# A change to a kernel

A Trainium2 kernel in raw Bass. Each change is traced through the code before it is run; then its result is given, and at the end why.

## The inputs

The reference program's inputs, by name, type and shape:

~~~text
L0_attn_x: float32 [4, 512, 128]
L0_attn_Wq: float32 [128, 128]
L0_attn_bq: float32 [128]
L0_attn_Wk: float32 [128, 128]
L0_attn_bk: float32 [128]
L0_attn_Wv: float32 [128, 128]
L0_attn_bv: float32 [128]
L0_attn_Wo: float32 [128, 128]
L0_attn_bo: float32 [128]
L0_ffn_W_r: float32 [128, 128]
L0_ffn_W_k: float32 [128, 128]
L0_ffn_W_v: float32 [128, 128]
L0_ffn_mu_r: float32 [128]
L0_ffn_mu_k: float32 [128]
L0_c: float32 [4, 128]
L0_wmod: float32 [128, 768]
~~~

## The kernel

This version passes the check below. Parts that the changes do not touch are left out, as marked.

~~~python
import struct
from contextlib import ExitStack
import concourse.bass as bass
from concourse import mybir
F32 = mybir.dt.float32
BF16 = mybir.dt.bfloat16
ACT = mybir.ActivationFunctionType
ALU = mybir.AluOpType
AX = mybir.AxisListType
P = 128
EPS = 1e-5
GATE_FLOOR = 0.25
MASKED = -1e30
ONES = struct.unpack("<f", struct.pack("<I", 0x3F803F80))[0]
def adaln_block(nc, x, Wq, bq, Wk, bk, Wv, bv, Wo, bo, W_r, W_k, W_v, mu_r, mu_k, c, wmod, out):
    B, S, E = x.shape
    D = 8
    NT = S // P
    BLK = 64
    NB = S // BLK
    REACH = P // BLK
    WIN = 2 * REACH + 1
    PAIRS = E // D // 2
    GP = 4
    NG = PAIRS // GP
    NGROUPS = B * NG
    STEPS = NGROUPS * NB
    PARTS = 3
    PRODUCTS = [(0, 0), (0, 1), (0, 2), (1, 0), (1, 1), (2, 0)]
    MAX_ROW = len(PRODUCTS)
    VW = 32
    RING = 4
    LAG = 1
    UNITS = GP * NB // 2
    WARM = 20, 7, 5, 42
    WARM_BETWEEN = 2
    WARM_ROWS = 3
    OPENING = UNITS - 1
    CAUGHT_UP = [[(UNITS - 1, UNITS), (UNITS + 1,)], [(UNITS + 2,), (UNITS + 3,)], [(UNITS + 6,), (UNITS + 7,)]]
    BETWEEN = UNITS + 4, UNITS + 5
    assert E == P and S % P == 0 and NG * GP == PAIRS and GP * VW == P
    STATS, DEVIATION, NORMAL, NORMAL_END, TURN, Q, K, V, Q_END, K_END = range(10)
    PREPARE_AT = {2: [9, 11, 12, 13, 14, 15, 16, 17, 17, 18], 3: [15, 16, 19, 20, 22, 23, 24, 25, 26, 27]}
    (COLUMNS, SPREAD, SIZE, FLOOR, SPREAD_END, SIZE_END, FLOOR_END, BIAS, TURN_WEIGHTS, GATED, FOLD, FOLD_END) = range(12)
    GATES_AT = [2, 3, 4, 5, 6, 7, 8, 9, 9, 15, 28, 29]
    OUT_TURN, OUT, STATS2, DEVIATION2, NORMAL2, NORMAL2_END, TURN2, MIX_GATE, MIX_KEY, GATE, KEY, SQUARE, VALUE, SUM = range(14)
    FINISH_AT = {0: [20, 21, 22, 23, 24, 24, 27, 28, 31, 30, 33, 33, 35, 36],
                 1: [36, 37, 38, 39, 40, 40, 43, 44, 47, 46, 49, 49, 52, 53],
                 2: [51, 53, 55, 55, 56, 56, 57, 58, 58, 60, 61, 61, 63, 64]}
    MOVES_AT = {1: [(1, Q, 1), (2, K, 1), (3, Q_END, 1), (4, K_END, 1)],
                2: [(15, Q, 0), (16, K, 0), (18, Q_END, 0), (19, K_END, 0), (20, Q, 1), (21, K, 1), (22, Q_END, 1), (23, K_END, 1)],
                3: [(24, Q, 0), (25, K, 0), (27, Q_END, 0), (28, K_END, 0), (29, Q, 1), (30, K, 1), (31, Q_END, 1), (32, K_END, 1)]}
    COPIES_AT = {2: 9, 3: 23}
    ROWS_FROM = 3 * P
    HALF = NT // 2
    FINISHES = [(0, 0, NT), (1, 0, NT), (2, 0, NT), (3, 0, HALF), (3, HALF, NT)]
    HURRIED = B - 2
    TAIL = [(3, OUT_TURN), (3, OUT), (4, OUT_TURN), (3, STATS2), (3, DEVIATION2), (4, OUT), (4, STATS2), (4, DEVIATION2),
            (3, NORMAL2), (3, TURN2), (4, NORMAL2), (3, GATE), (4, TURN2), (3, KEY), (3, SQUARE), (4, GATE), (4, KEY),
            (4, SQUARE), (3, VALUE), (3, SUM), (4, VALUE), (4, SUM)]
    WARM_END = {(4, OUT): 14, (3, TURN2): 4}
    TILES_TO = [NT, 2 * NT, 3 * NT, 3 * NT + HALF, 4 * NT]
    ctx = ExitStack()
    with ctx:
        def sb(name, shape, dt=F32):
            return ctx.enter_context(nc.sbuf_tensor(name, shape, dt))
        def sem(name):
            return ctx.enter_context(nc.semaphore(name))
        pe, dve, act, pool, sp = nc.tensor, nc.vector, nc.scalar, nc.gpsimd, nc.sync
        xt = sb("xt", [P, B * NT, E])
        w_in = sb("w_in", [P, 7, E])
# ... lines 72 to 125 left out
        ps = ctx.enter_context(nc.psum_tensor("ps", [P, 4, 2, 512], F32))
# ... lines 127 to 134 left out
        MIX, SMALL, COPIES = 4 * 16, 5 * 16, 4 * 16
        MOVES = len(PRODUCTS) * 16
        OUTS = len(FINISHES) * 16
        slot_full = [sem(f"slot_full{n}") for n in range(4)]
        PLACE = {}
# ... lines 140 to 161 left out
        def full(*key):
            slot, bank, count = PLACE[key]
            return slot_full[slot], count
        def bank_of(*key):
            slot, bank, count = PLACE[key]
            return ps[:, slot, bank, :]
        def slot_of(*key):
            return ps[:, PLACE[key][0], :, :]
        def window(i):
            lo, hi = max(i - REACH, 0), min(i + REACH + 1, NB)
            return lo, hi, BLK * (lo - i + REACH), BLK * (hi - i + REACH)
        def group(n):
            return divmod(n, NG)
        def max_units(s, half):
            if s < len(CAUGHT_UP):
                return list(CAUGHT_UP[s][half])
            return [u for u in (UNITS + 4 + 2 * (s - 1) + half,) if u < NGROUPS * UNITS]
        def split_at(s):
            return [(n, h) for n in range(1, NGROUPS) for h in range(2) if s == NB * (n - 1) + 3 + 4 * h]
        def turned_at(s, half):
            return [(n, h) for n, h in split_at(s - 1) if half == ((n, h) == (NGROUPS - 1, 1))]
        def opening_at(q):
            return {2: [TURN], 5: [V], 11: [Q], 12: [K]}.get(q, [])
        def preparing_at(s):
            return [(1, Q_END)] * (s == 0) + [(1, K_END)] * (s == 1) + [(b, stage) for b, steps in PREPARE_AT.items() for stage, at in enumerate(steps) if s == at]
        def moving_at(s):
            return [(b, stage, g) for b, moves in MOVES_AT.items() for at, stage, g in moves if s == at]
        def gating_at(s):
            return [stage for stage, at in enumerate(GATES_AT) if s == at]
        def finishing_at(s):
            return [(f, stage) for f, steps in FINISH_AT.items() for stage, at in enumerate(steps) if s == at]
        def normalised_at(s):
            found = [(n, 0, NT) for n in range(NGROUPS - 1) if s == NB * (n + 1) + 2]
            return found + [(NGROUPS - 1, 0, HALF)] * (s == STEPS - 1)
        def ended_at(s):
            n, i = divmod(s, NB)
            if n == NGROUPS - 1 and i == NB // 2 - 1 + REACH:
                return [(n, 0, HALF)]
            return [(n, HALF if n == NGROUPS - 1 else 0, NT)] * (i == NB - 1)
        FULL_HIGH = slice(1, WIN, WIN - 2), slice(0, 3, 2)
        LOW_HIGH = slice(0, WIN, WIN - 1), slice(1, 3)
        LOW_FULL = slice(0, WIN - 1, WIN - 2), slice(1, 4, 2)
        LOW, HIGH = (slice(0, 1), slice(1, 2)), (slice(WIN - 1, WIN), slice(2, 3))
        def edges(i):
            return HIGH if i < REACH else LOW if i >= NB - REACH else LOW_HIGH
        def words(t):
            return t.rearrange("p a s -> p (a s)").bitcast(F32)
        def first_norm(b):
            if b == 1:
                return mean_var1[:, :, :], rstd1[:, :], xn1[:, :, :]
            return mean_var[:, 0, :, :], rstd[:, 0, :], xn[:, 0, :, :]
        def pe_program():
            held, filled_to, units, spare = {}, [0] * 4, [1], [0]
# ... lines 215 to 222 left out
            def unit(*key):
                slot = units[0] % 3
                units[0] += 1
                return ps[:, slot, :, :], place(key, slot, (0, 1))
            def bank(*key, at=(3, 0), roomy=False):
                slot, n = divmod(spare[0] % 6, 2) if roomy else at
                spare[0] += roomy
                return ps[:, slot, n, :], place(key, slot, (n,))
            def keep_warm(times, to):
                for t in range(times):
                    pe.transpose(to[:, 0:P], identF[:, :], identF[:, :])
            def turn_first(b, at=(3, 0)):
                pe.wait_ge(xn_set, NT * (b + 1))
                to, filled = bank("xnT", b, at=at)
                for t in range(NT):
                    e = pe.transpose(to[:, t * P:(t + 1) * P], first_norm(b)[2][:, t, :], identF[:, :])
                e.then_inc(filled)
            def project(b, k, at=(3, 0)):
                if k == 0:
                    pe.wait_ge(hT_set, b + 1)
# ... lines 243 to 245 left out
                pe.matmul(to, wqk[:, k, :], hT[:, b % 2, :], start=True, stop=True).then_inc(filled)
            def project_v(b, at=(3, 0)):
                if b == 0:
                    pe.wait_ge(v_w_in, 16)
# ... lines 250 to 256 left out
            def prepare(b, stage):
                if stage == TURN:
                    turn_first(b)
                elif stage in (Q, K):
                    project(b, stage - Q, at=(3, 1) if (b, stage) == (1, K) else (3, 0))
                elif stage == V:
                    project_v(b)
# ... lines 264 to 269 left out
            def max_scores(q):
                n, u = divmod(q, UNITS)
                b, g = group(n)
                i2, pp = divmod(u, GP)
                if q == 0:
                    pe.wait_ge(band_set, 6)
                    pe.wait_ge(identB_set, 1)
                if u == 0:
                    pe.wait_ge(q_in[b][g], MOVES)
                    pe.wait_ge(k_in[b][g], MOVES)
                    if b:
                        pe.wait_ge(copied_in[b], COPIES)
                to, filled = unit("max", q)
                if 2 < q < OPENING and not opening_at(q):
                    keep_warm(WARM_BETWEEN, to[:, 0, 3 * P:4 * P])
                for j in range(2):
                    i = 2 * i2 + j
                    for m in range(2):
                        masked_in_place(to, m, j, FULL_HIGH if i == 0 else LOW_FULL if i == NB - 1 else edges(i))
                for j in range(2):
                    i = 2 * i2 + j
                    lo, hi, c0, c1 = window(i)
                    for m in range(2):
                        half_rows = slice(BLK * m, BLK * (m + 1))
                        e = pe.matmul(to[BLK * j:BLK * (j + 1), m, c0:c1],
                                      q_ops[b][half_rows, GP * g + pp, BLK * i:BLK * (i + 1)],
                                      k_ops[b][half_rows, GP * g + pp, BLK * lo:BLK * hi], start=False, stop=True,
                                      skip_group_check=True)
                e.then_inc(filled)
            def turn_maxima(n, h, to):
                pe.wait_ge(parts_set, 2 * n + h + 1)
                return pe.transpose(to[0:2 * PARTS * GP * NB // 4, 0:P // 2].bitcast(BF16),
                                    max_parts[:, h, :, :, :, :].rearrange("p i m c a -> p (i m c a)"), identB[:, :])
            def exp_scores(s, half):
                n, i = divmod(s, NB)
                b, g = group(n)
                lo, hi, c0, c1 = window(i)
                for blk in range(NB // 2):
                    if half == 0 and i == max(2 * blk - REACH, 0):
                        pe.wait_ge(max_in[n][blk], 16)
                to, filled = unit("exp", s, half)
                for j in range(2):
                    for m in range(2):
                        masked_in_place(to, m, j, edges(i))
                for j in range(2):
                    for m in range(2):
                        half_rows = slice(BLK * m, BLK * (m + 1))
                        e = pe.matmul(to[BLK * j:BLK * (j + 1), m, c0:c1],
                                      k_ops[b][half_rows, GP * g + 2 * half + j, BLK * i:BLK * (i + 1)],
                                      q_ops[b][half_rows, GP * g + 2 * half + j, BLK * lo:BLK * hi], start=False, stop=True,
                                      skip_group_check=True)
                for n, h in turned_at(s, half):
                    e = turn_maxima(n, h, to[:, 0, ROWS_FROM:])
                    PLACE["rows", n, h] = PLACE["exp", s, half]
                e.then_inc(filled)
            def weighted_sums(s):
                n, i = divmod(s, NB)
                b, g = group(n)
                lo, hi, c0, c1 = window(i)
                pe.wait_ge(probs_set, 2 * (s + 1))
                if i == 0:
                    if g == 0:
                        pe.wait_ge(v1_set, b + 1)
                        if b == 0:
                            pe.wait_ge(hi_set, 6)
                    if n:
                        pe.wait_ge(sums_out, n)
                if n == NGROUPS - 1 and i == NB // 2 + REACH:
                    pe.wait_ge(sums_out, NGROUPS)
                for pp in range(GP):
                    e = pe.matmul(ps_sum[VW * pp:VW * (pp + 1), BLK * lo:BLK * hi], vals[b][:, i, GP * g + pp, :],
                                  probs[:, s % RING, pp, c0:c1], start=(i == 0), stop=(i == NB - 1),
                                  skip_group_check=True)
                e.then_inc(pv_done)
            def normalise(n, t0, t1):
                pe.wait_ge(sums_out, n + 1 + (t0 > 0))
                to, filled = bank("sums", n, t0, roomy=t0 > 0)
                for t in range(t0, t1):
                    e = pe.transpose(to[:, t * P:(t + 1) * P], sums_T[:, n % 2, t * P:(t + 1) * P], identF[:, :])
                e.then_inc(filled)
            def gate(stage):
                if stage == COLUMNS:
                    pe.wait_ge(wmod_rest_in, 16)
                    to, filled = bank("mod2")
                    for k, j in enumerate((3, 4)):
                        e = pe.matmul(to[:, k * B:(k + 1) * B], wmod_sb[:, j * E:(j + 1) * E], siluT[:, :], start=True, stop=True)
                    e.then_inc(filled)
                elif stage in (SPREAD, SPREAD_END):
                    k = (stage - SPREAD) // (SPREAD_END - SPREAD)
                    to, filled = bank("gates", k)
                    for t in range(2):
                        b = 2 * k + t
                        e = pe.matmul(to[:, t * 2 * E:(t + 1) * 2 * E], siluT[:, b:b + 1].to_broadcast([P, P]),
                                      wmod_sb[:, :].rearrange("p (k e) -> p k e", k=6)[:, 2::3, :], start=True, stop=True)
                    e.then_inc(filled)
                elif stage == TURN_WEIGHTS:
                    pe.wait_ge(mix_in, MIX)
                    to, filled = bank("mixes")
                    for k in range(3):
                        e = pe.transpose(to[:, k * E:(k + 1) * E], w_in[:, 4 + k, :], identF[:, :])
                    e.then_inc(filled)
            def finish(f, stage):
                b, t0, t1 = FINISHES[f]
                if stage == OUT_TURN:
                    pe.wait_ge(o_set, NG * b + NG + (t0 > 0))
                    to, filled = bank("o", f, roomy=b == B - 1)
                    for t in range(t0, t1):
                        e = pe.transpose(to[:, t * P:(t + 1) * P], o_tok[:, t, :], identF[:, :])
                    e.then_inc(filled)
                elif stage == OUT:
                    pe.wait_ge(oT_set, f + 1)
                    if f == 0:
                        pe.wait_ge(gated_set, 2)
                    to, filled = bank("wo", f, roomy=b == B - 1)
                    for t in range(t0, t1):
                        e = pe.matmul(to[:, t * P:(t + 1) * P], o_T[:, t * P:(t + 1) * P], wo_gated[:, b, :],
                                      start=True, stop=True)
                    e.then_inc(filled)
                elif stage == TURN2:
                    pe.wait_ge(xn2_set, TILES_TO[f])
                    to, filled = bank("xn2T", f, roomy=b == B - 1)
                    for t in range(t0, t1):
                        e = pe.transpose(to[:, t * P:(t + 1) * P], xn[:, 1, t, :], identF[:, :])
                    e.then_inc(filled)
                elif stage == GATE:
                    pe.wait_ge(h2_set, f + 1)
                    if f == 0:
                        pe.wait_ge(wT_set, 3)
                    if b < B - 1:
                        pe.wait_ge(mixed_set, 2 * f + 1)
                    else:
                        pe.wait_ge(wT_set, 7)
                    to, filled = bank("r", f, roomy=b == B - 1)
                    for t in range(t0, t1):
                        if b < B - 1:
                            e = pe.matmul(to[:, t * P:(t + 1) * P], mixed[:, 0, t * P:(t + 1) * P], wT[:, 5, :],
                                          start=True, stop=True)
                        for before in range(2 if b == B - 1 else 0):
                            e = pe.matmul(to[:, t * P:(t + 1) * P], h2[:, 1 - before + t * P:1 - before + (t + 1) * P],
                                          wT[:, before, :], start=before == 0, stop=before == 1, skip_group_check=True)
                    e.then_inc(filled)
                elif stage == KEY:
                    if b < B - 1:
                        pe.wait_ge(mixed_set, 2 * f + 2)
                    to, filled = bank("k2", f, roomy=b == B - 1)
                    if b < B - 1:
                        e = pe.matmul(to, wT[:, 6, :], mixed[:, 1, :], start=True, stop=True)
                    for before in range(2 if b == B - 1 else 0):
                        e = pe.matmul(to[:, P * t0:P * t1], wT[:, 2 + before, :], h2[:, 1 - before + P * t0:1 - before + P * t1],
                                      start=before == 0, stop=before == 1)
                    e.then_inc(filled)
                elif stage == VALUE:
                    pe.wait_ge(sq_set, f + 1)
                    to, filled = bank("v2", f, roomy=b == B - 1)
                    for t in range(t0, t1):
                        e = pe.matmul(to[:, t * P:(t + 1) * P], k_sq[:, t * P:(t + 1) * P], wv_gated[:, b, :],
                                      start=True, stop=True)
                    e.then_inc(filled)
# ... lines 428 to 450 left out
            def first_rows(h):
                to, filled = bank("rows", 0, h)
                turn_maxima(0, h, to[:, ROWS_FROM:]).then_inc(filled)
# ... lines 454 to 459 left out
            for s in range(STEPS + LAG):
                if s == REACH:
                    for q in BETWEEN:
                        max_scores(q)
                    pe.wait_ge(rows_out, 2)
                    keep_warm(WARM_ROWS, ps[:, 3, 0, :])
                if s < STEPS:
                    exp_scores(s, 0)
                if s == 1:
                    first_rows(1)
                for q in max_units(s, 0):
                    max_scores(q)
                if s < STEPS:
                    exp_scores(s, 1)
                for b, stage in preparing_at(s):
                    prepare(b, stage)
                for stage in gating_at(s):
                    gate(stage)
                for f, stage in finishing_at(s):
                    finish(f, stage)
                for n, t0, t1 in normalised_at(s):
                    normalise(n, t0, t1)
                for q in max_units(s, 1):
                    max_scores(q)
                if s >= LAG:
                    weighted_sums(s - LAG)
            finish(*TAIL[0])
            normalise(NGROUPS - 1, HALF, NT)
            for f, stage in TAIL[1:]:
                finish(f, stage)
                keep_warm(WARM_END.get((f, stage), 0), ps_sum)
        def act_program():
            def modulated(b):
                if b == 0:
                    act.wait_ge(modT_set, 2)
                elif b >= 2:
                    act.wait_ge(*full("v", b - 2))
                act.wait_ge(*full("xnT", b))
                act.activation(hT[:, b % 2, :], bank_of("xnT", b), ACT.Identity, bias=modT[:, 0, b:b + 1],
                               scale=modT[:, 1, b:b + 1]).then_inc(hT_set)
            def split_first(b, k):
                if k == 0 and b == 0:
                    act.wait_ge(cols_set, 2)
                if k == 0 and b:
                    act.wait_ge(rest_set, 2 * b)
                if k == 0 and b == 1:
                    act.wait_ge(lo_set, 2)
                if k == 0 and b >= 2:
                    for g in range(NG):
                        act.wait_ge(q_in[b - 2][g], MOVES)
# ... lines 510 to 515 left out
            def split_second(b, k):
                act.wait_ge(rest_set, 2 * b + k + 1)
                act.copy(qk_parts_of[b % 2][:, k, 1, :], qk_rest[:, k, :]).then_inc(mid_set)
# ... lines 519 to 526 left out
            def prepare(b, stage):
                if stage == TURN:
                    modulated(b)
                elif stage in (Q, K):
                    split_first(b, stage - Q)
                elif stage == V:
                    values(b)
                elif stage in (Q_END, K_END):
                    split_second(b, stage - Q_END)
            def move_maxima(n, h):
                if n:
                    for blk in (2 * h, 2 * h + 1):
                        act.wait_ge(max_in[n - 1][blk], 16)
                act.wait_ge(*full("rows", n, h))
                act.copy(max_rows[:, h, :], bank_of("rows", n, h)[0:2 * PARTS * GP * NB // 4, ROWS_FROM:ROWS_FROM + P // 2].bitcast(BF16)).then_inc(rows_out)
            def exp_scores(s, half):
                lo, hi, c0, c1 = window(s % NB)
                if s >= RING and half == 0:
                    act.wait_ge(pv_done, s - RING + 1)
                act.wait_ge(*full("exp", s, half))
                act.activation(probs[:, s % RING, half::2, c0:c1], slot_of("exp", s, half)[:, :, c0:c1], ACT.Exp).then_inc(probs_set)
            def sums(n, t0, t1, s):
                if n >= 2:
                    act.wait_ge(*full("sums", n - 2, 0))
                act.wait_ge(pv_done, s + 1)
                act.copy(sums_T[:, n % 2, P * t0:P * t1], ps_sum[:, P * t0:P * t1]).then_inc(sums_out)
            def gate(stage):
                if stage == TURN_WEIGHTS:
                    act.wait_ge(cols_set, 5)
                    act.wait_ge(*full("mixes"))
                    act.copy(wT[:, 4, :], bank_of("mixes")[:, 2 * E:3 * E]).then_inc(wT_set)
                    for k in range(2):
                        act.copy(wT[:, 5 + k, :], bank_of("mixes")[:, k * E:(k + 1) * E]).then_inc(wT_set)
                elif stage in (FOLD, FOLD_END):
                    k = (stage - FOLD) // (FOLD_END - FOLD)
                    act.wait_ge(wT_set, 3)
                    for before in range(2):
                        act.activation(wT[:, 2 * k + before, :], wT[:, 5 + k, :], ACT.Identity,
                                       scale=cols[:, 3 + k + 2 * before:4 + k + 2 * before]).then_inc(wT_set)
            def finish(f, stage):
                b, t0, t1 = FINISHES[f]
                ts, columns = slice(t0, t1), slice(P * t0, P * t1)
                before = min(f - 1, 2)
                if stage == OUT_TURN:
                    if f:
                        act.wait_ge(*full("wo", before))
                    act.wait_ge(*full("o", f))
                    act.activation(o_T[:, columns], bank_of("o", f)[:, columns], ACT.Identity, bias=cols[:, 2:3],
                                   scale=2.0).then_inc(oT_set)
                elif stage == TURN2:
                    if f == 0:
                        act.wait_ge(h2_zero, 1)
                        act.wait_ge(mod2_set, 2)
                    else:
                        act.wait_ge(mixed_set, 2 * min(f, B - 1))
                    act.wait_ge(*full("xn2T", f))
                    act.activation(h2[:, 1 + P * t0:1 + P * t1], bank_of("xn2T", f)[:, columns], ACT.Identity,
                                   bias=modT[:, 2, b:b + 1], scale=modT[:, 3, b:b + 1]).then_inc(h2_set)
                elif stage == GATE:
                    if f:
                        act.wait_ge(y_set, before + 1)
                    act.wait_ge(*full("r", f))
                    act.activation(gate_r[:, ts, :].rearrange("p t e -> p (t e)"), bank_of("r", f)[:, columns], ACT.Tanh,
                                   scale=0.5).then_inc(r_set)
                elif stage == KEY:
                    if f:
                        act.wait_ge(x2_set, before + 1)
                    act.wait_ge(*full("k2", f))
                    act.activation(k_relu[:, columns], bank_of("k2", f)[:, columns], ACT.Relu).then_inc(relu_set)
                elif stage == SQUARE:
                    if f:
                        act.wait_ge(*full("v2", before))
                    act.wait_ge(relu_set, f + 1)
                    act.square(k_sq[:, columns], k_relu[:, columns]).then_inc(sq_set)
# ... lines 601 to 611 left out
            split_first(0, 0)
            split_first(0, 1)
            split_second(0, 0)
            split_second(0, 1)
            values(0)
            act.copy(vals[1][:, :, :, :].rearrange("p i h w -> p (i h w)"),
                     zero_col.to_broadcast([P, NB * PAIRS * VW])).then_inc(vals1_cleared)
            for q in range(OPENING):
                for stage in opening_at(q):
                    prepare(1, stage)
                if q == UNITS // 2:
                    move_maxima(0, 0)
                    place_maxima(act, 0, 0)
            for s in range(STEPS + LAG + 1):
                if s < STEPS:
                    exp_scores(s, 0)
                if s == 1:
                    move_maxima(0, 1)
                    place_maxima(act, 0, 1)
                for n, h in turned_at(s, 0):
                    move_maxima(n, h)
                for n, t0, t1 in ended_at(s - LAG - 1) if s > LAG else []:
                    if t1 == NT:
                        sums(n, t0, t1, s - LAG - 1)
                if s < STEPS:
                    exp_scores(s, 1)
                for n, h in turned_at(s, 1):
                    move_maxima(n, h)
                for b, stage in preparing_at(s):
                    prepare(b, stage)
                for stage in gating_at(s):
                    gate(stage)
                for f, stage in finishing_at(s):
                    finish(f, stage)
            for f, stage in TAIL:
                finish(f, stage)
        def dve_program():
            steps = [0]
            def step(instruction):
                instruction.then_inc(dve_steps)
                steps[0] += 1
            def deviation(source, at, u, mv, made):
                for t, tile in zip(at, source):
                    step(dve.bn_stats(stats[:, u, t, :], xt[:, tile, :]))
                dve.wait_ge(dve_steps, steps[0])
                for t in at:
                    dve.bn_aggr(mv[:, t, :], stats[:, u, t, :]).then_inc(made)
            def first_deviation(b, t0, t1):
# ... lines 660 to 665 left out
                deviation(range(NT * b + t0, NT * b + t1), range(t0, t1), 0, mv, var_set)
            def normal(tiles, at, mv, rs, to, made):
                for t, tile in zip(at, tiles):
                    dve.tensor_scalar(to[:, t, :], xt[:, tile, :], mv[:, t, 0:1], rs[:, t:t + 1],
                                      ALU.subtract, ALU.mult).then_inc(made)
            def first_normal(b):
                dve.wait_ge(rstd_set, b + 1)
                mv, rs, to = first_norm(b)
                normal(range(NT * b, NT * (b + 1)), range(NT), mv, rs, to, xn_set)
            def rest_of(k):
                dve.wait_ge(hi_set, k + 1)
                dve.scalar_tensor_tensor(qk_rest[:, k, :], bank_of("qk", 0, k), cols[:, k:k + 1],
                                         qk_parts_of[0][:, k, 0, :], ALU.add, ALU.subtract).then_inc(rest_set)
            def low_of(k):
                dve.wait_ge(mid_set, k + 1)
                dve.tensor_tensor(qk_parts_of[0][:, k, 2, :], qk_rest[:, k, :], qk_parts_of[0][:, k, 1, :],
                                  ALU.subtract).then_inc(lo_set)
            def values(b):
                dve.wait_ge(v0_set, b + 1)
                dve.tensor_copy(vals[b][BLK:P, :, :, 16:16 + D],
                                bank_of("v", b)[BLK:P, :].rearrange("p (i h d) -> p i h d", i=NB, d=D)).then_inc(v1_set)
            def prepare(b, stage):
                if stage in (STATS, DEVIATION):
                    first_deviation(b, HALF * (stage - STATS), HALF * (stage - STATS + 1))
# ... lines 690 to 701 left out
            def sums(n, t0, t1, s):
                dve.wait_ge(*full("sums", n - 2, 0))
                dve.wait_ge(pv_done, s + 1)
                dve.tensor_copy(sums_T[:, n % 2, P * t0:P * t1], ps_sum[:, P * t0:P * t1]).then_inc(sums_out)
            def normalise(n, t0, t1):
                b, g = group(n)
                ts, nt = slice(t0, t1), t1 - t0
                if n and g == 0:
                    dve.wait_ge(*full("o", b - 1))
                dve.wait_ge(*full("sums", n, t0))
                turned = bank_of("sums", n, t0)[:, P * t0:P * t1].rearrange("p (t h w) -> p t h w", t=nt, w=16)
                step(dve.reciprocal(inv[:, n % 2, ts, :], turned[:, :, :, D]))
                dve.wait_ge(dve_steps, steps[0])
                dst = o_tok[:, ts, :].rearrange("p t (g h d) -> p t g h d", g=NG, d=D)[:, :, g, :, :]
                dve.tensor_tensor(dst, turned[:, :, :, 0:D],
                                  inv[:, n % 2, ts, :].unsqueeze(3).to_broadcast([P, nt, 2 * GP, D]), ALU.mult).then_inc(o_set)
            def gate(stage):
                if stage == COLUMNS:
                    dve.wait_ge(*full("mod2"))
                    made = bank_of("mod2")[:, 0:2 * B].rearrange("p (k b) -> p k b", k=2)
                    dve.tensor_copy(modT[:, 2:3, :], made[:, 0:1, :]).then_inc(mod2_set)
                    dve.tensor_scalar(modT[:, 3:4, :], made[:, 1:2, :], 1.0, None, ALU.add).then_inc(mod2_set)
                elif stage in (SPREAD, SPREAD_END):
                    k = (stage - SPREAD) // (SPREAD_END - SPREAD)
                    dve.wait_ge(*full("gates", k))
                    dve.tensor_scalar(g_sign[:, k, :], bank_of("gates", k), 0.0, 0.5, ALU.is_ge, ALU.subtract).then_inc(g_set)
                elif stage in (SIZE, SIZE_END):
                    k = (stage - SIZE) // (SIZE_END - SIZE)
                    dve.wait_ge(g_set, 2 * k + 1)
                    dve.scalar_tensor_tensor(g_size[:, k, :], g_sign[:, k, :], 2.0, bank_of("gates", k), ALU.mult, ALU.mult).then_inc(g_set)
                elif stage in (FLOOR, FLOOR_END):
                    k = (stage - FLOOR) // (FLOOR_END - FLOOR)
                    dve.wait_ge(g_set, 2 * k + 2)
                    dve.scalar_tensor_tensor(g_size[:, k, :], g_size[:, k, :], GATE_FLOOR, g_sign[:, k, :], ALU.max, ALU.mult).then_inc(gates_set)
            def finish(f, stage):
                b, t0, t1 = FINISHES[f]
                ts, columns = slice(t0, t1), slice(P * t0, P * t1)
                hurried, before = b >= HURRIED, min(f - 1, 2)
                xb = xt[:, NT * b + t0:NT * b + t1, :]
                if stage == OUT:
                    dve.wait_ge(biased, b + 1)
                    dve.wait_ge(*full("wo", f))
                    dve.tensor_tensor(xb, bank_of("wo", f)[:, columns].rearrange("p (t e) -> p t e", e=E), xb,
                                      ALU.add).then_inc(x1_set)
                elif stage == STATS2:
                    if f:
                        dve.wait_ge(rstd2_set, before + 1)
                        dve.wait_ge(xn2_set, TILES_TO[before])
                    dve.wait_ge(x1_set, f + 1)
                    end = t1 if hurried else HALF
                    deviation(range(NT * b + t0, NT * b + end), range(t0, end), 1, mean_var[:, 1, :, :], var2_set)
                elif stage == DEVIATION2 and not hurried:
                    deviation(range(NT * b + HALF, NT * b + t1), range(HALF, t1), 1, mean_var[:, 1, :, :], var2_set)
                elif stage == NORMAL2 and hurried:
                    dve.wait_ge(*full("xn2T", before))
                    dve.wait_ge(rstd2_set, f + 1)
                    normal(range(NT * b + t0, NT * b + t1), range(t0, t1), mean_var[:, 1, :, :], rstd[:, 1, :], xn[:, 1, :, :], xn2_set)
                elif stage == MIX_GATE and b == HURRIED:
                    dve.wait_ge(*full("v2", f - 1))
                    dve.wait_ge(h2_set, f + 1)
                    dve.tensor_tensor(h2_diff[:, :], h2[:, 0:S], h2[:, 1:1 + S], ALU.subtract).then_inc(diff_set)
                    dve.wait_ge(*full("k2", f - 1))
                    dve.wait_ge(diff_set, f + 1)
                    for k in range(2):
                        dve.scalar_tensor_tensor(mixed[:, k, :], h2_diff[:, :], cols[:, 5 + k:6 + k], h2[:, 1:1 + S],
                                                 ALU.mult, ALU.add).then_inc(mixed_set)
                elif stage == VALUE:
                    if f:
                        dve.wait_ge(x2_set, before + 1)
                    dve.wait_ge(*full("v2", f))
                    dve.scalar_tensor_tensor(y2[:, ts, :].rearrange("p t e -> p (t e)"),
                                             gate_r[:, ts, :].rearrange("p t e -> p (t e)"), 1.0, bank_of("v2", f)[:, columns],
                                             ALU.add, ALU.mult).then_inc(y_set)
                elif stage == SUM and hurried:
                    dve.wait_ge(y_set, f + 1)
                    dve.tensor_tensor(xb, xb, y2[:, ts, :], ALU.add).then_inc(x2_set)
# ... lines 778 to 835 left out
        def pool_program():
            steps = [0]
            def step(instruction):
                instruction.then_inc(pool_steps)
                steps[0] += 1
            def inverse_deviation(to, variance, made):
                step(pool.tensor_scalar(to, variance, EPS, None, ALU.add))
                pool.wait_ge(pool_steps, steps[0])
                pool.tensor_tensor(to, to, minus_half[:, 0:to.shape[1]], ALU.pow).then_inc(made)
            def normal(u, b, t0, t1, made):
                for t in range(t0, t1):
                    pool.tensor_scalar(xn[:, u, t, :], xt[:, NT * b + t, :], mean_var[:, u, t, 0:1], rstd[:, u, t:t + 1],
                                       ALU.subtract, ALU.mult).then_inc(made)
            def rest_of(b, k):
                pool.wait_ge(hi_set, 4 * b + 2 * k)
                pool.tensor_tensor(qk_rest[:, k, :], qk32[:, k, :], qk_parts_of[b % 2][:, k, 0, :],
                                   ALU.subtract).then_inc(rest_set)
            def low_of(b, k):
                pool.wait_ge(mid_set, 2 * b + k + 1)
                pool.tensor_tensor(qk_parts_of[b % 2][:, k, 2, :], qk_rest[:, k, :], qk_parts_of[b % 2][:, k, 1, :],
                                   ALU.subtract).then_inc(lo_set)
            def first_inverse(b):
                pool.wait_ge(var_set, NT * (b + 1))
                mv, rs, to = first_norm(b)
                inverse_deviation(rs, mv[:, :, 1], rstd_set)
            def prepare(b, stage):
                if stage == DEVIATION:
                    first_inverse(b)
                elif stage == NORMAL:
                    pool.wait_ge(rstd_set, b + 1)
                    pool.wait_ge(*full("xnT", 0 if b == 2 else b - 1))
                    normal(0, b, 0, HALF, xn_set)
                elif stage == NORMAL_END:
                    normal(0, b, HALF, NT, xn_set)
                elif stage in (Q, K):
                    rest_of(b, stage - Q)
                elif stage in (Q_END, K_END):
                    low_of(b, stage - Q_END)
            def split_maxima(n, h):
                nm, rest = neg_max[:, n % 2, h, :, :, :], max_rest[:, h, :, :, :]
                parts = [max_parts[:, h, :, :, part, :] for part in range(PARTS)]
                if n:
                    pool.wait_ge(*full("rows", n - 1, h))
                pool.wait_ge(neg_max_set, UNITS * n + UNITS // 2 * (h + 1))
                step(pool.tensor_copy(parts[0], nm))
                pool.wait_ge(pool_steps, steps[0])
                step(pool.tensor_tensor(rest, nm, parts[0], ALU.subtract))
                pool.wait_ge(pool_steps, steps[0])
                step(pool.tensor_copy(parts[1], rest))
                pool.wait_ge(pool_steps, steps[0])
                pool.tensor_tensor(parts[2], rest, parts[1], ALU.subtract).then_inc(parts_set)
            def clear_vals(b):
                if b == 1:
                    pool.wait_ge(vals1_cleared, 1)
                else:
                    pool.memset(vals[b][:, :, :, :], 0.0).then_inc(vals_cleared)
                    pool.wait_ge(vals_cleared, b + 1 - (b > 0))
                for m in range(2):
                    if m:
                        pool.wait_ge(vals_set, 2 * b + 1)
                    pool.memset(vals[b][BLK * m:BLK * (m + 1), :, :, 16 * m + D:16 * m + D + 1], 1.0).then_inc(vals_set)
                pool.wait_ge(vals_set, 2 * b + 2)
            def gate(stage):
                if stage == BIAS:
                    pool.wait_ge(bo_in, 16)
                    pool.wait_ge(gates_set, 2)
                    pool.tensor_scalar(bo_rows[:, :], bo_rows[:, :], 2.0, None, ALU.mult).then_inc(gates_set)
                    pool.wait_ge(gates_set, 3)
                    pool.tensor_tensor(bo_gated[:, :, :], gates[:, :, 0, :], bo_rows[:, :].unsqueeze(1).to_broadcast([P, B, E]),
                                       ALU.mult).then_inc(bo_set)
                elif stage == GATED:
                    pool.wait_ge(wT_set, 1)
                    pool.wait_ge(mix_in, MIX)
                    pool.tensor_tensor(wo_gated[:, :, :], gates[:, :, 0, :], w_in[:, 3, :].unsqueeze(1).to_broadcast([P, B, E]),
                                       ALU.mult).then_inc(gated_set)
                    pool.tensor_tensor(wv_gated[:, :, :], gates[:, :, 1, :], wT[:, 4, :].unsqueeze(1).to_broadcast([P, B, E]),
                                       ALU.mult).then_inc(gated_set)
            def add_bias(b):
                xb = xt[:, NT * b:NT * (b + 1), :]
                pool.wait_ge(xn_set, NT * (b + 1))
                pool.wait_ge(bo_set, 1)
                pool.tensor_tensor(xb, xb, bo_gated[:, b, :].unsqueeze(1).to_broadcast([P, NT, E]), ALU.add).then_inc(biased)
# ... lines 918 to 929 left out
            def finish(f, stage):
                b, t0, t1 = FINISHES[f]
                hurried, before = b >= HURRIED, min(f - 1, 2)
                xb = xt[:, NT * b:NT * (b + 1), :]
                if stage == OUT_TURN and b < B - 1:
                    add_bias(b)
                elif stage == DEVIATION2:
                    if f:
                        pool.wait_ge(xn2_set, TILES_TO[before])
                    pool.wait_ge(var2_set, TILES_TO[f])
                    inverse_deviation(rstd[:, 1, t0:t1], mean_var[:, 1, t0:t1, 1], rstd2_set)
                elif stage == NORMAL2 and not hurried:
                    pool.wait_ge(rstd2_set, f + 1)
                    if f:
                        pool.wait_ge(*full("xn2T", f - 1))
                    normal(1, b, 0, HALF, xn2_set)
                elif stage == NORMAL2_END and not hurried:
                    normal(1, b, HALF, NT, xn2_set)
                elif stage == MIX_GATE and not hurried:
                    if f:
                        pool.wait_ge(*full("v2", f - 1))
                    pool.wait_ge(h2_set, f + 1)
                    pool.tensor_tensor(h2_diff[:, :], h2[:, 0:S], h2[:, 1:1 + S], ALU.subtract).then_inc(diff_set)
                    mix(f, 0)
                elif stage == MIX_KEY and not hurried:
                    mix(f, 1)
                elif stage == SUM and not hurried:
                    pool.wait_ge(y_set, f + 1)
                    pool.tensor_tensor(xb, xb, y2[:, :, :], ALU.add).then_inc(x2_set)
# ... lines 959 to 974 left out
                pool.affine_select(out=band[half_rows, 1, :], in_=band[half_rows, 1, :], compare_op=ALU.is_ge, fill=MASKED,
                                   base=0, pattern=[[1, BLK]], channel_multiplier=-1).then_inc(band_set)
                pool.affine_select(out=band[half_rows, 2, :], in_=band[half_rows, 2, :], compare_op=ALU.is_ge, fill=MASKED,
                                   base=0, pattern=[[-1, BLK]], channel_multiplier=1).then_inc(band_set)
            pool.wait_ge(band_set, 6)
            first_inverse(1)
            keys(pool, 0, 0, 0, hi_set, 2)
            keys(pool, 0, 0, 1, mid_set, 2)
            keys(pool, 0, 0, 2, lo_set, 2)
            for b in range(1, B):
                clear_vals(b)
            for q in range(OPENING):
                if opening_at(q) == [K]:
                    split_maxima(0, 1)
                for stage in opening_at(q):
                    prepare(1, stage)
                if q == UNITS // 2:
                    split_maxima(0, 0)
            for s in range(STEPS + LAG):
                for n, h in split_at(s):
                    split_maxima(n, h)
                for f, stage in finishing_at(s):
                    finish(f, stage)
                for stage in gating_at(s):
                    gate(stage)
                for b, stage in preparing_at(s):
                    prepare(b, stage)
                if s == STEPS - NB:
                    add_bias(B - 1)
            for f, stage in TAIL:
                finish(f, stage)
        def place_maxima(queue, n, h):
            b, g = group(n)
            count, blocks = 2 * PARTS * GP, NB // 4
            first = BLK - PARTS * D + MAX_ROW
            queue.wait_ge(rows_out, 2 * n + h + 1)
            for i in range(blocks):
                at = P * (blocks * h + i)
                queue.dma_start(q_ops[b][first:first + D * (2 * PARTS - 1) + 1:D, GP * g:GP * (g + 1), at:at + P],
                                max_rows[count * i:count * (i + 1), h, :]).then_inc(max_in[n][blocks * h + i], 16)
        def moved(queue, to, b, g, r, k, part, arrived):
            queue.dma_start(to[r:P:D, GP * g:GP * (g + 1), :],
                            qk_parts_of[b % 2][BLK * g:BLK * (g + 1), k, part, :]).then_inc(arrived, 16)
        def queries(queue, b, g, part, ready, count):
            if part == 0 and b == 0:
                queue.wait_ge(q0_cleared, 1)
            queue.wait_ge(ready, count)
            for r, product in enumerate(PRODUCTS):
                if product[0] == part:
                    moved(queue, q_ops[b], b, g, r, 0, part, q_in[b][g])
# ... lines 1025 to 1031 left out
        def sp_program():
            def load_x(b):
                sp.dma_start(xt[:, NT * b:NT * (b + 1), :], x[b].rearrange("(t p) e -> p t e", p=P)).then_inc(x_in[b], 16)
            def move(b, stage, g):
                if stage == Q:
# ... lines 1037 to 1045 left out
            def copy_constants(b):
                for ops in (q_ops, k_ops):
                    for r in range(MAX_ROW, D):
                        sp.dma_start(ops[b][r:P:D, :, :], ops[0][D - 1:P:D, :, :]).then_inc(copied_in[b], 16)
            def store(f):
                b, t0, t1 = FINISHES[f]
                sp.wait_ge(x2_set, f + 1)
                sp.dma_start(out[b].rearrange("(t p) e -> p t e", p=P)[:, t0:t1, :],
                             xt[:, NT * b + t0:NT * b + t1, :]).then_inc(out_done, 16)
            load_x(0)
            sp.dma_start(wmod_sb[:, 0:2 * E], wmod[:, 0:2 * E]).then_inc(wmod_in, 16)
            for n, w in enumerate((Wq, Wk)):
                sp.dma_start(w_in[:, n, :], w).then_inc(qk_w_in, 16)
            for n, v in enumerate((bq, bk, bv, mu_r, mu_k)):
                sp.dma_start(rows[n:n + 1, :], v.rearrange("(a d) -> a d", a=1)).then_inc(small_in, 16)
            load_x(1)
            sp.dma_start(w_in[:, 2, :], Wv).then_inc(v_w_in, 16)
            for g in range(1):
                for part, ready in enumerate((hi_set, mid_set, lo_set)):
                    queries(sp, 0, g, part, ready, 1)
            for part, ready in enumerate((hi_set, mid_set, lo_set)):
                queries(sp, 0, 1, part, ready, 1)
                keys(sp, 0, 1, part, ready, 2)
            sp.dma_start(wmod_sb[:, 2 * E:6 * E], wmod[:, 2 * E:6 * E]).then_inc(wmod_rest_in, 16)
            sp.dma_start(bo_rows[:, :], bo.rearrange("(a d) -> a d", a=1).to_broadcast([P, E])).then_inc(bo_in, 16)
            for n, w in enumerate((Wo, W_r, W_k, W_v)):
                sp.dma_start(w_in[:, 3 + n, :], w).then_inc(mix_in, 16)
            copy_constants(1)
            for b in range(2, B):
                load_x(b)
            for stage in (Q, K, Q_END, K_END):
                move(1, stage, 0)
            for s in range(STEPS + LAG):
                for n, h in split_at(s - 1):
                    place_maxima(sp, n, h)
                for b, stage, g in moving_at(s):
                    move(b, stage, g)
                for b, at in COPIES_AT.items():
                    if s == at:
                        copy_constants(b)
                for f, stage in finishing_at(s):
                    if stage == SUM:
                        store(f)
            for f in range(B - 1, len(FINISHES)):
                store(f)
            sp.wait_ge(out_done, OUTS)
        pe_program()
        act_program()
# ... lines 1094 to 1096 left out
_INS = ['L0_attn_x', 'L0_attn_Wq', 'L0_attn_bq', 'L0_attn_Wk', 'L0_attn_bk', 'L0_attn_Wv', 'L0_attn_bv',
        'L0_attn_Wo', 'L0_attn_bo', 'L0_ffn_W_r', 'L0_ffn_W_k', 'L0_ffn_W_v', 'L0_ffn_mu_r', 'L0_ffn_mu_k',
        'L0_c', 'L0_wmod']
def kernel(**inputs):
# ... lines 1101 to 1106 left out
    for name in _INS:
        a = _np.ascontiguousarray(inputs[name])
        arrays[f"in_{name}_dram"] = a
        args.append(nc.dram_tensor(f"in_{name}_dram", a.shape, _mybir.dt.from_np(a.dtype), kind="ExternalInput").ap())
    shape = inputs['L0_attn_x'].shape
    args.append(nc.dram_tensor("out_0_dram", shape, _mybir.dt.float32, kind="ExternalOutput").ap())
# ... lines 1113 to 1116 left out
~~~

## The check

Each version is built for the chip and then run in the instruction-level simulator with its race detector on. The run must end, and the outputs must be finite and agree with the reference within bounds. A version can fail by a data race, a semaphore race, a deadlock, NaN or inf, wrong values, a read of memory that it has not written, or a refusal by the build. The simulator fills memory that was never written with NaN and refuses most reads of bytes that still belong to an earlier tile. The race detector takes semaphore waits and drains, with what follows from them, as order. Queue order serves between TensorE's matmuls and transposes, except in the row-tile case below; on another engine it does not order a compute instruction's write after an earlier compute instruction's read, whatever the distance. It also counts as data races, when nothing orders them, two engines on one PSUM bank and 32-partition quadrant, reads included; two matmuls from different row tiles of one tiling mode into one bank and quadrant; and two Pool instructions in which different Q7 cores both read or both write the same 16 partitions, the cores being counted from each operand's start partition. A wait on an engine's compute instruction covers its earlier compute instructions. Most reads of SBUF or PSUM bytes last written under another tensor's name are refused, padding included.

## Change 1, to the kernel above

~~~diff
--- before.py
+++ after.py
@@ -34,7 +34,7 @@
     UNITS = GP * NB // 2
     WARM = 20, 7, 5, 42
     WARM_BETWEEN = 2
-    WARM_ROWS = 3
+    WARM_ROWS = 6
     OPENING = UNITS - 1
     CAUGHT_UP = [[(UNITS - 1, UNITS), (UNITS + 1,)], [(UNITS + 2,), (UNITS + 3,)], [(UNITS + 6,), (UNITS + 7,)]]
     BETWEEN = UNITS + 4, UNITS + 5
@@ -46,11 +46,11 @@
     OUT_TURN, OUT, STATS2, DEVIATION2, NORMAL2, NORMAL2_END, TURN2, MIX_GATE, MIX_KEY, GATE, KEY, SQUARE, VALUE, SUM = range(14)
     FINISH_AT = {0: [20, 21, 22, 23, 24, 24, 27, 28, 31, 30, 33, 33, 35, 36],
                  1: [36, 37, 38, 39, 40, 40, 43, 44, 47, 46, 49, 49, 52, 53],
-                 2: [51, 53, 55, 55, 56, 56, 57, 58, 58, 60, 61, 61, 63, 64]}
+                 2: [51, 53, 55, 55, 56, 56, 58, 59, 59, 61, 62, 62, 63, 64]}
     MOVES_AT = {1: [(1, Q, 1), (2, K, 1), (3, Q_END, 1), (4, K_END, 1)],
                 2: [(15, Q, 0), (16, K, 0), (18, Q_END, 0), (19, K_END, 0), (20, Q, 1), (21, K, 1), (22, Q_END, 1), (23, K_END, 1)],
                 3: [(24, Q, 0), (25, K, 0), (27, Q_END, 0), (28, K_END, 0), (29, Q, 1), (30, K, 1), (31, Q_END, 1), (32, K_END, 1)]}
-    COPIES_AT = {2: 9, 3: 23}
+    COPIES_AT = {2: 6, 3: 10}
     ROWS_FROM = 3 * P
     HALF = NT // 2
     FINISHES = [(0, 0, NT), (1, 0, NT), (2, 0, NT), (3, 0, HALF), (3, HALF, NT)]
@@ -181,15 +181,19 @@
         def turned_at(s, half):
             return [(n, h) for n, h in split_at(s - 1) if half == ((n, h) == (NGROUPS - 1, 1))]
         def opening_at(q):
-            return {2: [TURN], 5: [V], 11: [Q], 12: [K]}.get(q, [])
+            return {2: [TURN], 5: [V], 12: [Q]}.get(q, [])
         def preparing_at(s):
-            return [(1, Q_END)] * (s == 0) + [(1, K_END)] * (s == 1) + [(b, stage) for b, steps in PREPARE_AT.items() for stage, at in enumerate(steps) if s == at]
+            return [(1, stage) for at, stage in enumerate((K, Q_END, K_END)) if s == at] + [(b, stage) for b, steps in PREPARE_AT.items() for stage, at in enumerate(steps) if s == at]
         def moving_at(s):
             return [(b, stage, g) for b, moves in MOVES_AT.items() for at, stage, g in moves if s == at]
         def gating_at(s):
             return [stage for stage, at in enumerate(GATES_AT) if s == at]
         def finishing_at(s):
             return [(f, stage) for f, steps in FINISH_AT.items() for stage, at in enumerate(steps) if s == at]
+        def passing_at(s):
+            return bool({stage for b, stage in preparing_at(s)} & {TURN, Q, K, V} or normalised_at(s)
+                        or set(gating_at(s)) & {COLUMNS, SPREAD, SPREAD_END, TURN_WEIGHTS}
+                        or {stage for f, stage in finishing_at(s)} & {OUT_TURN, OUT, TURN2, GATE, KEY, VALUE})
         def normalised_at(s):
             found = [(n, 0, NT) for n in range(NGROUPS - 1) if s == NB * (n + 1) + 2]
             return found + [(NGROUPS - 1, 0, HALF)] * (s == STEPS - 1)
@@ -280,7 +284,7 @@
                     if b:
                         pe.wait_ge(copied_in[b], COPIES)
                 to, filled = unit("max", q)
-                if 2 < q < OPENING and not opening_at(q):
+                if 2 < q < UNITS + 6 and not opening_at(q):
                     keep_warm(WARM_BETWEEN, to[:, 0, 3 * P:4 * P])
                 for j in range(2):
                     i = 2 * i2 + j
@@ -322,10 +326,13 @@
                     e = turn_maxima(n, h, to[:, 0, ROWS_FROM:])
                     PLACE["rows", n, h] = PLACE["exp", s, half]
                 e.then_inc(filled)
-            def weighted_sums(s):
+            def weighted_sums(s, piece=0, pieces=1):
                 n, i = divmod(s, NB)
                 b, g = group(n)
                 lo, hi, c0, c1 = window(i)
+                middle = (lo + hi + 1) // 2
+                lo, hi = (lo if piece == 0 else middle), (hi if piece == pieces - 1 else middle)
+                c0, c1 = BLK * (lo - i + REACH), BLK * (hi - i + REACH)
                 pe.wait_ge(probs_set, 2 * (s + 1))
                 if i == 0:
                     if g == 0:
@@ -340,7 +347,8 @@
                     e = pe.matmul(ps_sum[VW * pp:VW * (pp + 1), BLK * lo:BLK * hi], vals[b][:, i, GP * g + pp, :],
                                   probs[:, s % RING, pp, c0:c1], start=(i == 0), stop=(i == NB - 1),
                                   skip_group_check=True)
-                e.then_inc(pv_done)
+                if piece == pieces - 1:
+                    e.then_inc(pv_done)
             def normalise(n, t0, t1):
                 pe.wait_ge(sums_out, n + 1 + (t0 > 0))
                 to, filled = bank("sums", n, t0, roomy=t0 > 0)
@@ -479,10 +487,13 @@
                     finish(f, stage)
                 for n, t0, t1 in normalised_at(s):
                     normalise(n, t0, t1)
+                pieces = 2 if max_units(s, 1) and (s - LAG) % NB and s >= LAG and not passing_at(s) else 1
+                if pieces == 2:
+                    weighted_sums(s - LAG, 0, pieces)
                 for q in max_units(s, 1):
                     max_scores(q)
                 if s >= LAG:
-                    weighted_sums(s - LAG)
+                    weighted_sums(s - LAG, pieces - 1, pieces)
             finish(*TAIL[0])
             normalise(NGROUPS - 1, HALF, NT)
             for f, stage in TAIL[1:]:
@@ -621,7 +632,6 @@
                     prepare(1, stage)
                 if q == UNITS // 2:
                     move_maxima(0, 0)
-                    place_maxima(act, 0, 0)
             for s in range(STEPS + LAG + 1):
                 if s < STEPS:
                     exp_scores(s, 0)
@@ -984,13 +994,13 @@
             for b in range(1, B):
                 clear_vals(b)
             for q in range(OPENING):
-                if opening_at(q) == [K]:
-                    split_maxima(0, 1)
                 for stage in opening_at(q):
                     prepare(1, stage)
                 if q == UNITS // 2:
                     split_maxima(0, 0)
             for s in range(STEPS + LAG):
+                if s == 0:
+                    split_maxima(0, 1)
                 for n, h in split_at(s):
                     split_maxima(n, h)
                 for f, stage in finishing_at(s):
@@ -999,7 +1009,7 @@
                     gate(stage)
                 for b, stage in preparing_at(s):
                     prepare(b, stage)
-                if s == STEPS - NB:
+                if s == STEPS - NB - 4:
                     add_bias(B - 1)
             for f, stage in TAIL:
                 finish(f, stage)
@@ -1070,6 +1080,7 @@
             sp.dma_start(bo_rows[:, :], bo.rearrange("(a d) -> a d", a=1).to_broadcast([P, E])).then_inc(bo_in, 16)
             for n, w in enumerate((Wo, W_r, W_k, W_v)):
                 sp.dma_start(w_in[:, 3 + n, :], w).then_inc(mix_in, 16)
+            place_maxima(sp, 0, 0)
             copy_constants(1)
             for b in range(2, B):
                 load_x(b)
~~~

### Trace

**Step 1, the hunks in order.**
- `WARM_ROWS` 3 to 6: more transposes into `ps[:, 3, 0, :]` at s == 2.
- `FINISH_AT[2]`: TURN2, both MIX stages and GATE move one step later (58, 59, 59, 61); KEY and SQUARE go to 62.
- `COPIES_AT`: constants for batches 2 and 3 go out at s = 6 and 10, into `q_ops`/`k_ops`, `copied_in`.
- `opening_at`/`preparing_at`: batch 1's Q at q = 12; K, Q_END, K_END at s = 0, 1, 2.
- `passing_at`: new helper.
- `max_scores`: `keep_warm` up to q = 21.
- `weighted_sums`: split by columns into two pieces, `pv_done` on the last.
- PE loop: piece 0 ahead of `max_units(s, 1)`.
- ACT drops `place_maxima(act, 0, 0)`; SP gains it before `copy_constants(1)`.
- Pool: `split_maxima(0, 1)` at s == 0; `add_bias(B - 1)` at s = 52 instead of 56.

**Step 2, constants.** The banks hold 512 fp32 and NT tiles of 128, so NT = 4, S = 512, NB = 8, REACH = 2, PAIRS = 8, NG = 2, UNITS = 16. The `FINISHES` table gives B = 4, so NGROUPS = 8 and STEPS = 64.

**Step 3, does the split cover the same columns?** For i = 1: lo, hi = 0, 4 and middle = 2. Piece 0 covers blocks 0..2 with c 64..192, and piece 1 covers 2..4 with c 192..320; the whole was 64..320. For i = 4: lo, hi = 2, 6, wait, window is 2..7 because hi = i + REACH + 1, so middle = 5; pieces 2..5 (c 0..192) and 5..7 (c 192..320). For i = 7: 5..8, middle 7, c 0..128 and 128..192. With `pieces=1` the ends stay lo and hi. For i = 1, hi is likewise 1 + 3 = 4, as used. No column is lost or doubled.

**Step 4, do the accumulation bits survive?** `start=(i == 0)` would be harmful if issued twice: the Trainium skill's PSUM page says a second `first_mm` clears the whole bank on those quadrants. The guard `(s - LAG) % NB` is zero at i = 0, so that trip has one piece. Later matmuls carry start False; columns first reached then have clear bits and overwrite. Both pieces of i = 7 carry stop, which changes nothing on the chip, and `skip_group_check=True` is set.

**Step 5, can piece 0 wait for something that waits on `max_units(s, 1)`?** Piece 0 waits `probs_set` 2s, i.e. ACT's exp(s-1, 1). Units rotate through three slots in the order e0, m0, e1, m1 per step, so m0(s) reuses the slot of e1(s-1). The reuse wait sits in left-out lines, but those must wait for ACT's read of that slot for the bank to be safe. Piece 0 is issued after m0(s), so it adds no dependency. Step 2 has COLUMNS and takes one piece; step 1 has i = 0. `max_units` ends with s = 54, so the `sums_out` wait at i = 6 of group 7 (s = 63) meets one piece.

**Step 6, `pv_done`.** One increment per step remains, on the last matmul of piece 1. TensorE matmuls complete in order, so ACT's `pv_done, s - RING + 1` and the `sums` waits cover piece 0 also.

**Step 7, batch 1's K in (3, 1).** All eight banks belong to `ps`, so `ps_sum` is presumably the one K uses; its definition is left out. Is K read before weighted sums begin? K is projected on PE at s = 0. `weighted_sums(0)` runs at s = 1 after `pe.wait_ge(hi_set, 6)`. The count is 2 for batch 0 and 4 for batch 1, consistent with `hi_set, 4 * b + 2 * k`, so 6 means ACT has done K. ACT does it at s = 0 after exp(0, 0) and exp(0, 1), neither of which needs `pv_done`. No cycle.

**Step 8, the part chain.** Q at 12: Pool `rest_of` waits hi 4. Pool s = 0: `split_maxima(0, 1)` waits `neg_max_set` 16, met from unit 15, which PE issues at s = 0 with half 0. Then K waits hi 6. ACT s = 1 waits rest 3, s = 2 waits rest 4; Pool `low_of` waits mid 3 and 4. The order of Q, K, Q_END, K_END is unchanged, so counts keep their meaning. PE's `first_rows(1)` at s = 1 waits parts 2, available from Pool's s = 0.

**Step 9, bank (3, 0) in the opening.** `first_rows(0)` is called in left-out lines. ACT moves rows (0, 0) at q = 8 before Q. Previously Q filled (3, 0) at 11 and ACT could reach it only after the rows, so those rows precede 11 on PE; Q at 12 keeps that. `keep_warm(WARM_ROWS)` comes after `rows_out` 2, an ACT increment behind its reads of (3, 0).

**Step 10, longer `keep_warm`.** It writes columns 384..512 of bank 0 after `unit()` has acquired the slot and before the masks. Scores end at column 320. "rows" share a unit only from s = 4 (`split_at(3)`), while q = 21 is issued at s = 2. Nothing live is overwritten.

**Step 11, SP and `place_maxima(0, 0)`.** Rows_out 1 needs parts, maxima, and loads all issued earlier on SP (`x` 0 and 1, `v_w_in`, queries and keys of both groups). It needs no `copied_in[1]`: that gates q >= 32. PE exp(0, 0) waits `max_in[0][0]` and `[0][1]`, which this call raises; blocks 2 and 3 come from ACT's call at s = 1. SP then waits in `move(1, K_END, 0)` for Pool's s = 2 work, which depends on ACT and PE up to s = 2 and on nothing later of SP. No circle.

**Step 12, earlier copies.** Rows r = 6, 7 of batches 2 and 3 are written from row 7 of batch 0. Maxima land in rows 46, 54, ..86, all 6 mod 8, so the source is untouched. Could `ops[3]` be `ops[0]`'s storage, still read until s = 15? The allocation is left out; a copy from `ops[0]` onto itself would be odd, and `ops[2]`, `ops[1]` as aliases would already have raced at 9 and 23. The suspicion stays a small one.

**Step 13, `add_bias(3)` at 52.** It waits `xn_set` 16, so all first normals of batch 3 are done. `biased` counts stay ordered: batch 2 at s = 51, batch 3 at 52.

**Step 14, `FINISH_AT[2]`.** At s = 58 PE now issues TURN2 and then `normalise(6)`, both in (3, 0). ACT reads xn2T in its step 58 after waiting `mixed_set` 4, from f = 1. DVE's `normalise(6)` waits on other engines only for that fill and `o` of f = 2 (s = 51). MIX at 59 waits h2 3; GATE 61 waits mixed 5; KEY 62 waits 6; VALUE 63 follows SQUARE 62. Stage order within f = 2 is kept. DVE's own loop is left out.

**Step 15, weighing.** No printed line yields a fault. The riskiest new access is batch 1's K projection at s = 0 in what is presumably the sums bank, closed by `pe.wait_ge(hi_set, 6)`; second are the earlier constant copies, whose buffers are unseen. The forecast is that the version passes.

Verdict before the run: it passes the check (chance of passing: 80 in 100).

### Result

The version passed the check. It also gave the right result on a Trainium2 chip.

## Why change 1 passed

A near version failed with a data race:

~~~text
RaceCondition: Single-core race (core 0)
READ(xt) without proper synchronization with prior op WRITE(xt) which is Pool instruction #153, but this READ is only synchronized with Pool instructions through #152.
Prior Instruction I-4761 :  PL TensorTensor wait:S[bo_set]>=1 out=[dt.float32@xt_set+1024:[[2048, 128], [1, 512]]] in=[dt.float32@xt_set+1024:[[2048, 128], [1, 512]], dt.float32@bo_gated_set+256:[[512, 128], [0, 4], [1, 128]]] op=AluOpType.add  update:S[biased]++1
[cut]
~~~

From that version to this one:

~~~diff
--- before.py
+++ after.py
@@ -1010,5 +1010,5 @@
                 for b, stage in preparing_at(s):
                     prepare(b, stage)
-                if s == STEPS - 2 * NB + 2:
+                if s == STEPS - NB - 4:
                     add_bias(B - 1)
             for f, stage in TAIL:
~~~

The count `biased` says how many batches have had their bias added, not which. DVE reads batch 2 in `finish(2, OUT)` after `dve.wait_ge(biased, b + 1)`, that is 3. Pool raises it once per `add_bias`, so 3 stands for batch 2 only if batch 2's add is the third. `finishing_at` puts that add at s = 51 (`FINISH_AT[2]` starts with 51). `if s == STEPS - NB - 4:` puts batch 3's at 64 - 8 - 4 = 52, so it is fourth.

The near version had `STEPS - 2 * NB + 2`, which is 50. Batch 3's add then came third and batch 2's fourth, so DVE's wait for 3 was met one add too early.

The message agrees. The unordered write is an `xt_set+1024` add with `bo_gated_set+256`. With 512 elements of `xt` and 128 of `bo_gated` per batch, both offsets name batch 2. The read is covered "only ... through #152", and the write is #153. The reader is not named; it is likely the `xb` operand of DVE's `OUT` for f = 2.

The deciding rule comes from the code and the message: a wait on a shared count covers the increments in Pool's issue order up to that value, whatever batch they served. The other moves, split sums and earlier copies included, passed together with this one and on the chip.

The trace in hindsight. The forecast was right. Step 13 decided it: it put batch 2's add at s = 51 and batch 3's at 52 and noted that the `biased` counts stay ordered, though it did not quote DVE's wait for 3. Step 3 is false at first in "lo, hi = 2, 6" for i = 4; the window is 2 to 7, which the same sentence then uses. Step 11 is false in listing the keys of both groups among the transfers issued earlier on SP: `keys(pool, 0, 0, 0, hi_set, 2)` and the two lines after it issue group 0's keys on Pool, and SP issues only group 1's. The last step ranked the K projection and the constant copies as riskiest, not this order. Step 7 guessed which bank `ps_sum` uses, step 9 leaned on the unseen call of `first_rows(0)`, step 5 on unseen slot waits, and step 12 on unseen allocations. The pass settles that none of these faults for the checker, the possible sharing of batch 3's operands with batch 0's included.

To carry over. When a call that raises a shared counter is moved in one engine's program, list all its calls in issue order and check that each waiter's value still names the call whose data it reads.
